# Attention inner loop: the max subtraction on VectorE and the exponentials on ScalarE handle score groups in pairs, with the lead between engines adjusted

A Trainium2 kernel in raw Bass, reviewed for correctness before it was run.

## The reference

~~~python
import numpy as np
import jax
import jax.numpy as jnp
def _softmax(x, axis=-1):
    return jax.nn.softmax(x, axis=axis)
def _gelu(x):
    return jax.nn.gelu(x, approximate=True)
def _silu(x):
    return jax.nn.silu(x)
def _sigmoid(x):
    return jax.nn.sigmoid(x)
def _layernorm(x, axis=-1, eps=1e-5):
    m = jnp.mean(x, axis=axis, keepdims=True)
    v = jnp.var(x, axis=axis, keepdims=True)
    return (x - m) / jnp.sqrt(v + eps)
def _scatter_add(tgt, idx, src, axis=0):
    return tgt.at[idx].add(src)
def _segment_sum(src, seg, n):
    return jax.ops.segment_sum(src, seg, n)
kernel_name = 'mk_conv_preact_d1_conv_nchw256_61aab5'
def setup_inputs(seed: int = 0):
    np.random.seed(seed)
    _w = jnp.asarray
    def _rec_inputs():
        import jax
        import jax.numpy as jnp
        _gk = jax.random.key(seed)
        x = -0.0002928 + 1 * jax.random.normal(jax.random.fold_in(_gk, 1), (4, 256, 64, 64), jnp.float32)
        return x
    x = _rec_inputs()
    def _L0_conv_setup():
        import jax, jax.numpy as jnp
        import numpy as np
        B, C, H, W = (4, 256, 64, 64)
        CQ = C // 4
        key = jax.random.key(seed)
        k1, k2, k3, k4, k5 = jax.random.split(key, 5)
        x = jax.random.normal(k1, (B, C, H, W), dtype=jnp.float32)
        Wq = jax.random.normal(k2, (CQ, C), dtype=jnp.float32) * (1.0 / np.sqrt(C))
        Wk = jax.random.normal(k3, (CQ, C), dtype=jnp.float32) * (1.0 / np.sqrt(C))
        Wv = jax.random.normal(k4, (C, C), dtype=jnp.float32) * (1.0 / np.sqrt(C))
        gamma = jax.random.normal(k5, (1,), dtype=jnp.float32)
        return {'x': x, 'Wq': Wq, 'Wk': Wk, 'Wv': Wv, 'gamma': gamma}
    _L0_conv_all = _L0_conv_setup()
    _L0_conv_in = {k: v for k, v in _L0_conv_all.items() if k in ('Wq', 'Wk', 'Wv', 'gamma', )}
    del _L0_conv_all
    return {
        "x": x,
        "L0_conv_Wq": _L0_conv_in["Wq"],
        "L0_conv_Wk": _L0_conv_in["Wk"],
        "L0_conv_Wv": _L0_conv_in["Wv"],
        "L0_conv_gamma": _L0_conv_in["gamma"],
    }
def reference(x, L0_conv_Wq, L0_conv_Wk, L0_conv_Wv, L0_conv_gamma):
    import jax
    import jax.numpy as jnp
    def _L0_conv_ref(x, Wq, Wk, Wv, gamma):
        import jax, jax.numpy as jnp
        import numpy as np
        B, C, H, W = (4, 256, 64, 64)
        CQ = C // 4
        size = x.shape
        xf = x.reshape(size[0], size[1], -1)
        f = jnp.einsum('qc,bcn->bqn', Wq, xf)
        g = jnp.einsum('qc,bcn->bqn', Wk, xf)
        h = jnp.einsum('vc,bcn->bvn', Wv, xf)
        scores = jnp.einsum('bqn,bqm->bnm', f, g)
        beta = jax.nn.softmax(scores, axis=1)
        o = jnp.einsum('bvn,bnm->bvm', h, beta)
        out = gamma[0] * o + xf
        return out.reshape(size)
    def _gn(v, G=32, eps=1e-5):
        B_, C_, H_, W_ = v.shape
        g = v.reshape(B_, G, C_ // G, H_, W_)
        m = jnp.mean(g, axis=(2, 3, 4), keepdims=True)
        s = jnp.var(g, axis=(2, 3, 4), keepdims=True)
        return ((g - m) / jnp.sqrt(s + eps)).reshape(v.shape)
    def _ln_c(v, eps=1e-6):
        m = jnp.mean(v, axis=1, keepdims=True)
        s = jnp.var(v, axis=1, keepdims=True)
        return (v - m) / jnp.sqrt(s + eps)
    def _ln_t(v, eps=1e-5):
        m = jnp.mean(v, axis=-1, keepdims=True)
        s = jnp.var(v, axis=-1, keepdims=True)
        return (v - m) / jnp.sqrt(s + eps)
    def _to_tokens(v):
        B_, C_, H_, W_ = v.shape
        return v.reshape(B_, C_, H_ * W_).transpose(0, 2, 1)
    def _from_tokens(t, like):
        B_, C_, H_, W_ = like.shape
        return t.transpose(0, 2, 1).reshape(B_, C_, H_, W_)
    x = x + _L0_conv_ref(_gn(x), L0_conv_Wq, L0_conv_Wk, L0_conv_Wv, L0_conv_gamma)
    return x
_drawn_inputs = setup_inputs
def setup_inputs(seed=0):
    import zlib
    import numpy as np
    out = dict(_drawn_inputs(seed))
    spreads = {}
    factors = {}
    for name, (base, spread) in spreads.items():
        noise = np.random.default_rng([zlib.crc32(name.encode()), seed]).standard_normal(out[name].shape)
        drawn = base * np.exp(spread * noise) if base else spread * noise
        out[name] = jnp.asarray(drawn.astype(out[name].dtype))
    for name, factor in factors.items():
        out[name] = (out[name] * factor).astype(out[name].dtype)
    return out
~~~

## The kernel before

This version passed the check below.

~~~python
import concourse.bass as bass
from concourse import mybir
from contextlib import ExitStack
def groupnorm_attention(nc, x, wqT, wkT, wvT, gamma, out):
    f32, f16, i32 = mybir.dt.float32, mybir.dt.float16, mybir.dt.int32
    ALU, ACT, AX = mybir.AluOpType, mybir.ActivationFunctionType, mybir.AxisListType
    BATCH, C, N = x.shape
    P = 128
    H = C // P
    CQ = wqT.shape[1]
    M = 256
    CPB = N // M
    K = BATCH * CPB
    T = N // P
    GT = 4
    G = T // GT
    GW = GT * M
    MB2 = M // P
    RING = 4
    FGW = 512
    NFG = N // FGW
    NPC = 4
    PC = N // NPC
    VW = 528
    VL0 = 264
    GN = 8
    NG = 32 // GN
    QP = 32
    NQ = P // QP
    NB = M // QP
    CONSTS = 3 + 1 + 2 * NQ - 1
    EPS = 1e-5
    SHIFT = 8.0
    RSQRT_GUESS = 0x5F3759DF
    COEF = 23
    SUB_LEAD = 4
    EXP_LEAD = 3
    FG_FIRST = CPB - 3
    OB = 3
    STAT_FIRST = 1
    COEFS_AT = 5
    NORM_FIRST = 7
    assert 2 * CQ == P and C == H * P and G == NFG == 8 and MB2 == 2 and CPB == 16
    MID, END = 0, 1
    FG_AT = {place: i for i, place in enumerate(
        [(FG_FIRST, g, END) for g in range(7)] + [(FG_FIRST + 1, 0, END)])}
    V_AT = {place: i for i, place in enumerate([(CPB - 1, g, END) for g in range(7)])}
    V_LATE = {place: len(V_AT) + i for i, place in enumerate(
        [(0, 0, END), (0, 1, MID), (0, 1, END), (0, 2, END), (0, 3, MID), (0, 3, END), (0, 4, END),
         (0, 5, MID), (0, 5, END)])}
    NV = 2 * G
    assert len(FG_AT) == NFG and len(V_AT) + len(V_LATE) == NV
    xv = x.rearrange("b (h p) n -> b p h n", p=P)
    ov = out.rearrange("b (h p) n -> b p h n", p=P)
    with ExitStack() as ctx:
        def sb(name, shape, dt):
            return ctx.enter_context(nc.sbuf_tensor(name, shape, dt))
        def sem(name):
            return ctx.enter_context(nc.semaphore(name))
        F1 = sb("F1", [P, N], f16)
        GG = sb("GG", [P, 2, N], f16)
        G1, GL = GG[:, 0, :], GG[:, 1, :]
        V = sb("V", [P, T * VW], f16)
        XH = sb("XH", [P, H, N], f16)
        XL = sb("XL", [P, H, N], f16)
        wqkh = sb("wqkh", [P, H, P + CQ], f16)
        wqkl = sb("wqkl", [P, H, P + CQ], f16)
        wvh = sb("wvh", [P, H, C], f16)
        wvl = sb("wvl", [P, H, C], f16)
        gam = sb("gam", [P, 1], f32)
        ident = sb("ident", [P, P], f32)
        SC = sb("SC", [P, 2 * T * M], f32)
        x0 = SC[:, T * M:2 * T * M].rearrange("p (h n) -> p h n", h=H)
        wqk = SC[:, 0:H * (P + CQ)].rearrange("p (h q) -> p h q", h=H)
        wv = SC[:, H * (P + CQ):H * (P + CQ + C)].rearrange("p (h v) -> p h v", h=H)
        PH = sb("PH", [P, RING, GW], f16)
        PL = sb("PL", [P, RING, GW], f16)
        OSB = sb("OSB", [P, MB2, C], f32)
        OT = sb("OT", [P, H, MB2, NQ, QP], f32)
        ATT = sb("ATT", [P, H, MB2, NQ, QP], f32)
        RES = sb("RES", [P, 2, H, M], f32)
        xin = sb("xin", [P, H, PC], f32)
        xres = sb("xres", [P, H, M], f32)
        XM = sb("XM", [P, GW], f32)
        MT = sb("MT", [P, GW], f32)
        mxs = sb("mxs", [P, NQ, NB], f32)
        mxc = sb("mxc", [P, NB], f32)
        place = sb("place", [P, NQ, NB], f32)
        alike = sb("alike", [P, P], f32)
        rden = sb("rden", [P, MB2], f32)
        stats = sb("stats", [P, H, NPC * 2, 6], f32)
        mv = sb("mv", [P, H, 2], f32)
        cm = sb("cm", [P, 32], f32)
        cv = sb("cv", [P, 32], f32)
        tm = sb("tm", [P, NG, GN], f32)
        tv = sb("tv", [P, NG, GN], f32)
        gvar = sb("gvar", [P, NG], f32)
        gt = sb("gt", [P, NG], f32)
        bm = sb("bm", [P, NG, GN], f32)
        br = sb("br", [P, NG, GN], f32)
        nmean = sb("nmean", [P, 32], f32)
        nrstd = sb("nrstd", [P, 32], f32)
        rscale = sb("rscale", [P, 2, H], f32)
        rbias = sb("rbias", [P, 2, H], f32)
        O = ctx.enter_context(nc.psum_tensor("O", [P, OB, 512], f32))
        S = ctx.enter_context(nc.psum_tensor("S", [P, 2, GW], f32))
        MB = ctx.enter_context(nc.psum_tensor("MB", [P, 512], f32))
        mxq = MB[:, M:M + NB]
        gmean = MB[:, M + 32:M + 32 + NG]
        gr = MB[:, M + 64:M + 64 + NG]
        gd = MB[:, M + 96:M + 96 + 32].rearrange("p (a b) -> p a b", a=NG)
        gd2 = MB[:, M + 128:M + 128 + 32].rearrange("p (a b) -> p a b", a=NG)
        w_in = sem("w_in")
        x0_in = [sem(f"x0_in{i}") for i in range(NPC)]
        xin_in = sem("xin_in")
        xres_in = sem("xres_in")
        out_stored = [sem("out_stored0"), sem("out_stored1")]
        consts = sem("consts")
        places = sem("places")
        w_split = sem("w_split")
        w_hi = sem("w_hi")
        xin_read = sem("xin_read")
        x0_measured = sem("x0_measured")
        coef_step = sem("coef_step")
        coefs_ready = sem("coefs_ready")
        res_coefs = sem("res_coefs")
        xn_ready = sem("xn_ready")
        xh_ready = sem("xh_ready")
        xl_ready = [sem("xl_ready0"), sem("xl_ready1")]
        fg_ready = sem("fg_ready")
        fg_hi = sem("fg_hi")
        fg_done = sem("fg_done")
        g_in = [sem(f"g_in{i}") for i in range(NFG)]
        v_ready = sem("v_ready")
        v_hi = sem("v_hi")
        v_done = sem("v_done")
        s_ready = sem("s_ready")
        s_stored = sem("s_stored")
        s_maxed = sem("s_maxed")
        mx_turned = sem("mx_turned")
        mxq_ready = sem("mxq_ready")
        mxs_ready = sem("mxs_ready")
        mx_shared = sem("mx_shared")
        mxc_ready = sem("mxc_ready")
        mb_ready = sem("mb_ready")
        sub_ready = sem("sub_ready")
        exp_done = sem("exp_done")
        pl_ready = sem("pl_ready")
        weighed = sem("weighed")
        rden_ready = sem("rden_ready")
        osb_ready = sem("osb_ready")
        ot_ready = sem("ot_ready")
        osb_turned = sem("osb_turned")
        att_in = [sem(f"att_in{i}") for i in range(NQ)]
        res_ready = sem("res_ready")
        out_ready = sem("out_ready")
        last_ready = sem("last_ready")
        block = ctx.enter_context(nc.Block())
        def sc(s):
            k, g = divmod(s, G)
            first = (k % 2) * T * M + g * GW
            return SC[:, first:first + GW]
        def piece(p):
            return slice(p * PC, (p + 1) * PC)
        def halves(u):
            top, bottom = slice(0, CQ), slice(CQ, P)
            return (bottom, top) if u % 2 else (top, bottom)
        def bank(k, m):
            return O[:, (MB2 * k + m) % OB, :]
        def spare(k):
            return O[:, (MB2 * k + 2) % OB, :]
        def next_v(k, g, at):
            b, j = divmod(k, CPB)
            if (j, g, at) in V_AT and b + 1 < BATCH:
                return (b + 1) * NV + V_AT[j, g, at]
            if (j, g, at) in V_LATE and b > 0:
                return b * NV + V_LATE[j, g, at]
            return None
        def next_fg(k, g, at):
            b, j = divmod(k, CPB)
            if (j, g, at) in FG_AT and b + 1 < BATCH:
                return (b + 1) * NFG + FG_AT[j, g, at]
            return None
        @block.sync
        def _(sp):
            for q in range(NPC):
                sp.dma_start(x0[:, :, piece(q)], xv[0, :, :, piece(q)]).then_inc(x0_in[q], 16)
            sp.dma_start(wqk[:, :, 0:CQ], wqT.rearrange("(h p) q -> p h q", p=P)).then_inc(w_in, 16)
            sp.dma_start(wqk[:, :, CQ:P], wkT.rearrange("(h p) q -> p h q", p=P)).then_inc(w_in, 16)
            sp.dma_start(wqk[:, :, P:P + CQ], wqT.rearrange("(h p) q -> p h q", p=P)).then_inc(w_in, 16)
            sp.dma_start(wv[:, :, :], wvT.rearrange("(h p) v -> p h v", p=P)).then_inc(w_in, 16)
            sp.dma_start(gam[:, :], gamma).then_inc(w_in, 16)
            def residual_input(k):
                b, j = divmod(k, CPB)
                sp.dma_start(xres[:, :, :], xv[b, :, :, j * M:(j + 1) * M]).then_inc(xres_in, 16)
            def store(k):
                b, j = divmod(k, CPB)
                if k == K - 1:
                    sp.wait_ge(last_ready, 1)
                else:
                    sp.wait_ge(out_ready, k + 1)
                sp.dma_start(ov[b, :, :, j * M:(j + 1) * M], RES[:, k % 2, :, :]).then_inc(out_stored[k % 2], 16)
            def regroup(k):
                sp.wait_ge(osb_turned, k + 1)
                if k > 0:
                    sp.wait_ge(out_ready, k)
                for q in range(NQ):
                    for i in range(NQ):
                        sp.dma_start(ATT[q * QP:(q + 1) * QP, :, :, i, :],
                                     OT[i * QP:(i + 1) * QP, :, :, q, :]).then_inc(att_in[q], 16)
            def load(b, p):
                sp.dma_start(xin[:, :, :], xv[b, :, :, piece(p)]).then_inc(xin_in, 16)
            def double_g(u):
                f, g = halves(u)
                n = slice(u % NFG * FGW, (u % NFG + 1) * FGW)
                sp.wait_ge(fg_done, u + 1)
                sp.dma_start(GG[f, :, n], GG[g, :, n]).then_inc(g_in[u % NFG], 16)
            residual_input(0)
            for u in range(NFG):
                double_g(u)
            for k in range(K):
                b, j = divmod(k, CPB)
                if k > 0:
                    regroup(k - 1)
                    store(k - 1)
                if k + 1 < K:
                    sp.wait_ge(res_ready, k + 1)
                    residual_input(k + 1)
                if b + 1 < BATCH:
                    p = j - STAT_FIRST + 1
                    if 0 <= p < NPC:
                        if p > 0:
                            sp.wait_ge(xin_read, b * NPC + p)
                        elif b > 0:
                            sp.wait_ge(xl_ready[1], NPC * (b + 1))
                            sp.wait_ge(xl_ready[0], NPC * (b + 1))
                        load(b + 1, p)
                    p = j - NORM_FIRST + 1
                    if j == STAT_FIRST + NPC - 1:
                        sp.wait_ge(xin_read, (b + 1) * NPC)
                        load(b + 1, 0)
                    elif 0 < p < NPC:
                        sp.wait_ge(xl_ready[1], NPC * (b + 1) + p)
                        load(b + 1, p)
                    for place, i in FG_AT.items():
                        if place[0] == j:
                            double_g((b + 1) * NFG + i)
            store(K - 1)
            for parity in range(2):
                sp.wait_ge(out_stored[parity], 16 * K // 2)
        @block.gpsimd
        def _(pool):
            pool.memset(V[:, :].rearrange("p (t w) -> p t w", w=VW)[:, :, C:C + 1], 1.0).then_inc(consts, 1)
            pool.memset(ident[:, :], 0.0).then_inc(consts, 1)
            pool.wait_ge(consts, 2)
            pool.affine_select(out=ident[:, :], in_=ident[:, :], compare_op=ALU.not_equal, fill=1.0,
                               base=0, pattern=[[-1, P]], channel_multiplier=1).then_inc(consts, 1)
            pool.memset(alike[:, :], 0.0).then_inc(consts, 1)
            for i, shift in enumerate(range(QP - P, P, QP)):
                pool.wait_ge(consts, 4 + i)
                pool.affine_select(out=alike[:, :], in_=alike[:, :], compare_op=ALU.not_equal, fill=1.0,
                                   base=shift, pattern=[[-1, P]], channel_multiplier=1).then_inc(consts, 1)
            for q in range(NPC):
                pool.wait_ge(xh_ready, 2 * q + 2)
                pool.tensor_tensor(XL[:, 1, piece(q)], x0[:, 1, piece(q)], XH[:, 1, piece(q)],
                                   ALU.subtract).then_inc(xl_ready[1], 1)
            def low_weights(s):
                pool.wait_ge(exp_done, s + 1)
                pool.tensor_tensor(PL[:, s % RING, :], sc(s), PH[:, s % RING, :], ALU.subtract).then_inc(pl_ready, 1)
            def residual(k):
                b = k // CPB
                pool.wait_ge(res_coefs, b + 1)
                pool.wait_ge(xres_in, 16 * (k + 1))
                if k >= 2:
                    pool.wait_ge(out_stored[k % 2], 16 * (k // 2))
                for h in range(H):
                    r = pool.tensor_scalar(RES[:, k % 2, h, :], xres[:, h, :], rscale[:, b % 2, h:h + 1],
                                           rbias[:, b % 2, h:h + 1], ALU.mult, ALU.add)
                r.then_inc(res_ready, 1)
            def add_attention(k):
                for q in range(NQ):
                    pool.wait_ge(att_in[q], 16 * NQ * (k + 1))
                pool.wait_ge(res_ready, k + 1)
                flat = "p h m q n -> p (h m q n)"
                r = RES[:, k % 2, :, :].rearrange("p h n -> p (h n)")
                pool.tensor_tensor(r, r, ATT[:, :, :, :, :].rearrange(flat), ALU.add).then_inc(out_ready, 1)
            def low_input(b, p):
                for h in range(H):
                    pool.wait_ge(xh_ready, 2 * (NPC * b + p) + h + 1)
                    pool.tensor_tensor(XL[:, h, piece(p)], xin[:, h, :], XH[:, h, piece(p)],
                                       ALU.subtract).then_inc(xl_ready[h], 1)
            for s in range(EXP_LEAD):
                low_weights(s)
            for n in range(K * G):
                k, g = divmod(n, G)
                b, j = divmod(k, CPB)
                if n + EXP_LEAD < K * G:
                    low_weights(n + EXP_LEAD)
                if g == 4:
                    residual(k)
                if g == 5 and k > 0:
                    add_attention(k - 1)
                if g == 6 and b + 1 < BATCH and NORM_FIRST <= j < NORM_FIRST + NPC:
                    low_input(b + 1, j - NORM_FIRST)
        @block.tensor
        def _(pe):
            mm = nc.tensor.matmul
            def project_fg(u, o):
                b, i = divmod(u, NFG)
                for h in range(H):
                    pe.wait_ge(xl_ready[h], b * NPC + i // 2 + 1)
                n = slice(i * FGW, (i + 1) * FGW)
                w = slice(i % 2 * CQ, i % 2 * CQ + P)
                for h in range(H):
                    mm(o, wqkh[:, h, w], XH[:, h, n], start=h == 0, stop=False)
                    mm(o, wqkl[:, h, w], XH[:, h, n], start=False, stop=False)
                    m = mm(o, wqkh[:, h, w], XL[:, h, n], start=False, stop=h == H - 1)
                m.then_inc(fg_ready, 1)
            def project_v(u, bank):
                for i in range(2):
                    t = u % NV * 2 + i
                    o = bank[:, i * C:(i + 1) * C]
                    for h in range(H):
                        xh, xl = XH[:, h, t * P:(t + 1) * P], XL[:, h, t * P:(t + 1) * P]
                        mm(o, xh, wvh[:, h, :], start=h == 0, stop=False)
                        mm(o, xh, wvl[:, h, :], start=False, stop=False)
                        m = mm(o, xl, wvh[:, h, :], start=False, stop=h == H - 1)
                m.then_inc(v_ready, 1)
            def scores(q):
                k, g = divmod(q, G)
                cols = slice((k % CPB) * M, (k % CPB + 1) * M)
                def rows(a, i):
                    t = (g + a) * GT + i
                    return slice(t * P, (t + 1) * P)
                def to(a, i):
                    return S[:, a, i * M:(i + 1) * M]
                for a in range(2):
                    if q > 0:
                        pe.wait_ge(s_maxed, q)
                        pe.wait_ge(s_stored, q - 1 + a)
                    for i in (0, 2):
                        mm(to(a, i), F1[:, rows(a, i)], G1[:, cols], start=True, stop=False)
                for i in (0, 2, 1, 3):
                    for a, half in enumerate((slice(0, CQ), slice(CQ, P))):
                        mm(to(a, i), F1[half, rows(a, i)], GL[half, cols], start=i % 2 == 1, stop=i % 2 == 0)
                for a in range(2):
                    for i in (1, 3):
                        m = mm(to(a, i), F1[:, rows(a, i)], G1[:, cols], start=False, stop=True)
                    m.then_inc(s_ready, 1)
            def weigh(n, m):
                k, g = divmod(n, G)
                o = bank(k, m)
                for i in range(GT):
                    t = g * GT + i
                    vh = V[:, t * VW:t * VW + C + 1]
                    vl = V[:, t * VW + VL0:t * VW + VL0 + C]
                    cols = slice(i * M + m * P, i * M + (m + 1) * P)
                    mm(o[:, 0:C + 1], PH[:, n % RING, cols], vh, start=t == 0, stop=False)
                    mm(o[:, 0:C], PH[:, n % RING, cols], vl, start=False, stop=False)
                    w = mm(o[:, 0:C + 1], PL[:, n % RING, cols], vh, start=False, stop=t == T - 1)
                if m == MB2 - 1:
                    w.then_inc(weighed, 1)
            def share_maxima(c, o):
                pe.wait_ge(mxs_ready, c + 1)
                mm(o[:, 0:NQ * NB], alike[:, :], mxs[:, :, :].rearrange("p i j -> p (i j)"),
                   start=True, stop=True).then_inc(mx_shared, 1)
            def turn_output(k):
                pe.wait_ge(osb_ready, MB2 * (k + 1))
                for h in range(H):
                    for m in range(MB2):
                        r = nc.tensor.transpose(spare(k)[:, h * M + m * P:h * M + (m + 1) * P],
                                                OSB[:, m, h * P:(h + 1) * P], ident[:, :])
                r.then_inc(ot_ready, 1)
            pe.wait_ge(consts, CONSTS)
            pe.wait_ge(w_split, 2)
            for i in range(NFG):
                if i >= OB:
                    pe.wait_ge(fg_done, i - OB + 1)
                project_fg(i, O[:, i % OB, :])
                if i % 2 == 1 and i >= 3:
                    pe.wait_ge(fg_done, i - 1)
                    if i == 3:
                        pe.wait_ge(g_in[0], 16)
                    scores((i // 2 - 1) * 2)
            pe.wait_ge(fg_done, NFG)
            scores(G - 2)
            for u in range(NV):
                if u >= 2:
                    pe.wait_ge(v_done, u - 1)
                project_v(u, O[:, u % 2, :])
                if u % 2 == 1 and u < G:
                    scores(G + u - 1)
                if u == 8:
                    share_maxima(0, O[:, 2, :])
            def extra(k, g, at):
                u = next_fg(k, g, at)
                if u is not None:
                    pe.wait_ge(osb_ready, MB2 * k)
                    pe.wait_ge(fg_done, u)
                    project_fg(u, spare(k))
                u = next_v(k, g, at)
                if u is not None:
                    pe.wait_ge(osb_ready, MB2 * k)
                    pe.wait_ge(v_done, u)
                    project_v(u, spare(k))
            for n in range(K * G):
                k, g = divmod(n, G)
                b, j = divmod(k, CPB)
                if g % 2 == 0 and k + 2 < K:
                    nb, i = divmod(k + 2, CPB)
                    if i == 0:
                        pe.wait_ge(fg_done, nb * NFG + g + 2)
                    if g == 0 and i % 2 == 0:
                        pe.wait_ge(g_in[i // 2], 16 * (nb + 1))
                    if g == 4:
                        pe.wait_ge(mxc_ready, k + 2)
                    scores(n + 2 * G)
                pe.wait_ge(pl_ready, n + 1)
                if g == 0:
                    if k == 0:
                        pe.wait_ge(mxc_ready, 1)
                    if j == FG_FIRST + 1 and b + 1 < BATCH:
                        pe.wait_ge(fg_done, (b + 1) * NFG + 7)
                    if j == FG_FIRST + 2 and b + 1 < BATCH:
                        pe.wait_ge(fg_done, (b + 2) * NFG)
                if j == 0:
                    pe.wait_ge(v_done, b * NV + max(2 * g + 2, len(V_AT)) if b else NV)
                if g == 0 and j == 1:
                    pe.wait_ge(v_done, (b + 1) * NV)
                weigh(n, 0)
                extra(k, g, MID)
                if g == 3 and k + 1 < K:
                    read = min(n + 2 * G + 1, K * G)
                    pe.wait_ge(s_stored, read)
                    pe.wait_ge(s_maxed, read)
                    share_maxima(k + 1, S[:, 0, :])
                if g == 0 and k > 0:
                    pe.wait_ge(osb_ready, MB2 * (k - 1) + 1)
                weigh(n, 1)
                extra(k, g, END)
            turn_output(K - 1)
        @block.scalar
        def _(act):
            def store(q):
                act.wait_ge(s_ready, q + 1)
                if q % 2 == 1:
                    act.wait_ge(s_maxed, q)
                if q >= 2 * G:
                    act.wait_ge(pl_ready, q - 2 * G + 1)
                nc.scalar.activation(sc(q), S[:, q % 2, :], ACT.Copy).then_inc(s_stored, 1)
            def exps(s):
                act.wait_ge(sub_ready, s + 1)
                if s >= RING:
                    act.wait_ge(weighed, s - RING + 1)
                nc.scalar.activation(PH[:, s % RING, :], sc(s), ACT.Exp, bias=SHIFT)
                nc.scalar.activation(sc(s), sc(s), ACT.Exp, bias=SHIFT).then_inc(exp_done, 1)
            def round_fg(u, o):
                f, g = halves(u)
                n = slice(u % NFG * FGW, (u % NFG + 1) * FGW)
                act.wait_ge(fg_ready, u + 1)
                nc.scalar.copy(F1[f, n], o[f, :])
                nc.scalar.copy(G1[g, n], o[g, :]).then_inc(fg_hi, 1)
            def round_v(u, o):
                first = u % NV * 2 * VW
                vh = V[:, first:first + 2 * VW].rearrange("p (t w) -> p t w", w=VW)[:, :, 0:C]
                act.wait_ge(v_ready, u + 1)
                nc.scalar.copy(vh, o.rearrange("p (t c) -> p t c", c=C)).then_inc(v_hi, 1)
            def extra(k, g, at):
                u = next_fg(k, g, at)
                if u is not None:
                    round_fg(u, spare(k))
                u = next_v(k, g, at)
                if u is not None:
                    round_v(u, spare(k))
            act.wait_ge(w_in, 80)
            nc.scalar.copy(wqkh[:, :, :], wqk[:, :, :])
            nc.scalar.copy(wvh[:, :, :], wv[:, :, :]).then_inc(w_hi, 1)
            for q in range(NPC):
                for h in range(H):
                    act.wait_ge(xn_ready, H * q + h + 1)
                    nc.scalar.copy(XH[:, h, piece(q)], x0[:, h, piece(q)]).then_inc(xh_ready, 1)
            for i in range(NFG):
                round_fg(i, O[:, i % OB, :])
                if i % 2 == 1 and i >= 3:
                    if i == 3:
                        for h in range(H):
                            act.wait_ge(xl_ready[h], NPC)
                    store(i - 3)
                    store(i - 2)
            store(G - 2)
            store(G - 1)
            for u in range(NV):
                round_v(u, O[:, u % 2, :])
                if u % 2 == 1 and u < G:
                    store(G + u - 1)
                    store(G + u)
            for s in range(EXP_LEAD):
                exps(s)
            for n in range(K * G):
                k, g = divmod(n, G)
                b, j = divmod(k, CPB)
                if n + EXP_LEAD < K * G:
                    exps(n + EXP_LEAD)
                if g % 2 == 0 and k + 2 < K:
                    store(n + 2 * G)
                    store(n + 2 * G + 1)
                extra(k, g, MID)
                extra(k, g, END)
                if g in (4, 6) and b + 1 < BATCH and NORM_FIRST <= j < NORM_FIRST + NPC:
                    p, h = j - NORM_FIRST, g // 2 - 2
                    act.wait_ge(xn_ready, H * ((b + 1) * NPC + p) + h + 1)
                    nc.scalar.copy(XH[:, h, piece(p)], xin[:, h, :]).then_inc(xh_ready, 1)
        @block.vector
        def _(dve):
            ve = nc.vector
            def stepper(n, before):
                done = [n * COEF + before]
                def step(ins):
                    done[0] += 1
                    ins.then_inc(coef_step, 1)
                    dve.wait_ge(coef_step, done[0])
                return step
            def group_means(n):
                step = stepper(n, 0)
                for h in range(H):
                    last = ve.bn_aggr(mv[:, h, :], stats[:, h, :, :].rearrange("p a b -> p (a b)"))
                step(last)
                ve.tensor_copy(cm[:, 0:H], mv[:, :, 0])
                step(ve.tensor_copy(cv[:, 0:H], mv[:, :, 1]))
                flat = "p a b -> p (a b)"
                ve.transpose(tm[:, :, :].rearrange(flat), cm[:, :])
                step(ve.transpose(tv[:, :, :].rearrange(flat), cv[:, :]))
                step(ve.tensor_reduce(gmean, tm[:, :, :], axis=AX.X, op=ALU.add))
                step(ve.tensor_scalar(gmean, gmean, 1.0 / GN, None, ALU.mult))
            def group_variances(n):
                step = stepper(n, 5)
                spread = gmean.unsqueeze(2).to_broadcast([P, NG, GN])
                ve.tensor_copy(bm[:, :, :], spread)
                step(ve.tensor_tensor(gd, tm[:, :, :], spread, ALU.subtract))
                step(ve.tensor_copy(tm[:, :, :], gd))
                step(ve.tensor_tensor(gd2, tm[:, :, :], gd, ALU.mult))
                step(ve.tensor_tensor(tv[:, :, :], tv[:, :, :], gd2, ALU.add))
                step(ve.tensor_reduce(gvar[:, :], tv[:, :, :], axis=AX.X, op=ALU.add))
                step(ve.tensor_scalar(gvar[:, :], gvar[:, :], 1.0 / GN, EPS, ALU.mult, ALU.add))
            def newton(step):
                step(ve.tensor_tensor(gt[:, :], gvar[:, :], gr, ALU.mult))
                step(ve.scalar_tensor_tensor(gt[:, :], gt[:, :], -0.5, gr, ALU.mult, ALU.mult))
                step(ve.scalar_tensor_tensor(gr, gt[:, :], 1.5, gr, ALU.add, ALU.mult))
            def guess_roots(n):
                step = stepper(n, 11)
                step(ve.tensor_scalar(gt[:, :].bitcast(i32), gvar[:, :].bitcast(i32), 1, None,
                                      ALU.logical_shift_right))
                step(ve.tensor_scalar(gr.bitcast(i32), gt[:, :].bitcast(i32), -1.0, float(RSQRT_GUESS),
                                      ALU.mult, ALU.add))
                newton(step)
            def finish_roots(n):
                step = stepper(n, 16)
                newton(step)
                newton(step)
            def spread_coefficients(n):
                step = stepper(n, 22)
                flat = "p a b -> p (a b)"
                ve.transpose(nmean[:, :], bm[:, :, :].rearrange(flat))
                step(ve.tensor_copy(br[:, :, :], gr.unsqueeze(2).to_broadcast([P, NG, GN])))
                ve.transpose(nrstd[:, :], br[:, :, :].rearrange(flat)).then_inc(coefs_ready, 1)
                dve.wait_ge(coefs_ready, n + 1)
                ve.tensor_scalar(rscale[:, n % 2, :], nrstd[:, 0:H], 1.0, None, ALU.add)
                ve.scalar_tensor_tensor(rbias[:, n % 2, :], nmean[:, 0:H], -1.0, nrstd[:, 0:H],
                                        ALU.mult, ALU.mult).then_inc(res_coefs, 1)
            def normalise(buf, h):
                return ve.tensor_scalar(buf, buf, nmean[:, h:h + 1], nrstd[:, h:h + 1], ALU.subtract, ALU.mult)
            def maximum(q):
                c, g = divmod(q, G)
                scores = S[:, q % 2, :]
                dve.wait_ge(s_ready, q + 1)
                if g == 0:
                    return
                if g == 1:
                    dve.wait_ge(s_stored, q)
                    if c > 0:
                        dve.wait_ge(mx_turned, c)
                    ve.tensor_tensor(XM[:, :], scores, sc(q - 1), ALU.max).then_inc(s_maxed, 2)
                    return
                if q % 2 == 0:
                    dve.wait_ge(s_stored, q + 1)
                dve.wait_ge(s_maxed, q + 1 if q % 2 == 0 else q - 1)
                ve.tensor_tensor(XM[:, :], scores, XM[:, :], ALU.max).then_inc(s_maxed, 1)
            def turn_maxima(c):
                dve.wait_ge(s_maxed, G * (c + 1))
                if c > 0:
                    dve.wait_ge(mxq_ready, c)
                ve.transpose(MT[:, :], XM[:, :]).then_inc(mx_turned, 1)
            def quadrant_maxima(c):
                dve.wait_ge(mx_turned, c + 1)
                ve.tensor_reduce(mxq, MT[:, :].rearrange("p (i j n) -> p j i n", i=GT, j=NB), axis=AX.XY,
                                 op=ALU.max).then_inc(mxq_ready, 1)
                dve.wait_ge(mxq_ready, c + 1)
                if c == 0:
                    dve.wait_ge(places, 2)
                else:
                    dve.wait_ge(mx_shared, c)
                ve.tensor_tensor(mxs[:, :, :], place[:, :, :], mxq.unsqueeze(1).to_broadcast([P, NQ, NB]),
                                 ALU.mult).then_inc(mxs_ready, 1)
            def column_maxima(c, o):
                dve.wait_ge(mx_shared, c + 1)
                if c > 0:
                    dve.wait_ge(mb_ready, c)
                ve.tensor_reduce(mxc[:, :], o[:, 0:NQ * NB].rearrange("p (i j) -> p j i", i=NQ), axis=AX.X,
                                 op=ALU.max).then_inc(mxc_ready, 1)
            def spread_maxima(c):
                dve.wait_ge(mxc_ready, c + 1)
                if c > 0:
                    dve.wait_ge(sub_ready, c * G)
                ve.transpose(MB[:, 0:M], mxc[:, :].unsqueeze(2).to_broadcast([P, NB, QP])).then_inc(mb_ready, 1)
            def subtract(s):
                k = s // G
                dve.wait_ge(mb_ready, k + 1)
                dve.wait_ge(s_stored, s + 1)
                tile = sc(s).rearrange("p (i m) -> p i m", i=GT)
                ve.tensor_tensor(tile, tile, MB[:, 0:M].unsqueeze(1).to_broadcast([P, GT, M]),
                                 ALU.subtract).then_inc(sub_ready, 1)
            def low_fg(u, o):
                f, g = halves(u)
                n = slice(u % NFG * FGW, (u % NFG + 1) * FGW)
                dve.wait_ge(fg_hi, u + 1)
                ve.tensor_tensor(F1[g, n], o[f, :], F1[f, n], ALU.subtract)
                ve.tensor_tensor(GL[g, n], o[g, :], G1[g, n], ALU.subtract).then_inc(fg_done, 1)
            def low_v(u, o):
                first = u % NV * 2 * VW
                group = V[:, first:first + 2 * VW].rearrange("p (t w) -> p t w", w=VW)
                dve.wait_ge(v_hi, u + 1)
                ve.tensor_tensor(group[:, :, VL0:VL0 + C], o.rearrange("p (t c) -> p t c", c=C),
                                 group[:, :, 0:C], ALU.subtract).then_inc(v_done, 1)
            def extra(k, g, at):
                u = next_fg(k, g, at)
                if u is not None:
                    low_fg(u, spare(k))
                u = next_v(k, g, at)
                if u is not None:
                    low_v(u, spare(k))
            def divide(k):
                dve.wait_ge(weighed, (k + 1) * G)
                for m in range(MB2):
                    r = ve.reciprocal(rden[:, m:m + 1], bank(k, m)[:, C:C + 1])
                r.then_inc(rden_ready, 1)
            def scale_output(k):
                dve.wait_ge(rden_ready, k + 1)
                if k > 0:
                    dve.wait_ge(osb_turned, k)
                for m in range(MB2):
                    ve.tensor_scalar(OSB[:, m, :], bank(k, m)[:, 0:C], rden[:, m:m + 1], gam[:, :],
                                     ALU.mult, ALU.mult).then_inc(osb_ready, 1)
            def turn_blocks(k):
                dve.wait_ge(osb_ready, MB2 * (k + 1))
                if k > 0:
                    for q in range(NQ):
                        dve.wait_ge(att_in[q], 16 * NQ * k)
                ve.transpose(OT[:, :, :, :, :].rearrange("p h m q n -> p h m (q n)"),
                             OSB[:, :, :].rearrange("p m (h c) -> p h m c", h=H)).then_inc(osb_turned, 1)
            def add_residual(k):
                dve.wait_ge(res_ready, k + 1)
                dve.wait_ge(ot_ready, 1)
                ve.tensor_tensor(RES[:, k % 2, :, :], spare(k).rearrange("p (h m) -> p h m", h=H),
                                 RES[:, k % 2, :, :], ALU.add).then_inc(last_ready, 1)
            ve.memset(place[:, :, :], 0.0).then_inc(places, 1)
            dve.wait_ge(places, 1)
            for i in range(NQ):
                last = ve.memset(place[i * QP:(i + 1) * QP, i, :], 1.0)
            last.then_inc(places, 1)
            ve.memset(cm[:, :], 0.0)
            ve.memset(cv[:, :], 1.0)
            for q in range(NPC):
                dve.wait_ge(x0_in[q], 16)
                for a in range(2 * q, 2 * q + 2):
                    for h in range(H):
                        last = ve.bn_stats(stats[:, h, a, :], x0[:, h, a * 512:(a + 1) * 512])
            last.then_inc(x0_measured, 1)
            dve.wait_ge(x0_measured, 1)
            group_means(0)
            group_variances(0)
            guess_roots(0)
            finish_roots(0)
            spread_coefficients(0)
            for q in range(NPC + 1):
                if q < NPC:
                    for h in range(H):
                        normalise(x0[:, h, piece(q)], h).then_inc(xn_ready, 1)
                if q > 0:
                    dve.wait_ge(xh_ready, 2 * q)
                    ve.tensor_tensor(XL[:, 0, piece(q - 1)], x0[:, 0, piece(q - 1)], XH[:, 0, piece(q - 1)],
                                     ALU.subtract).then_inc(xl_ready[0], 1)
                if q == 0:
                    dve.wait_ge(w_hi, 1)
                    ve.tensor_tensor(wqkl[:, :, :], wqk[:, :, :], wqkh[:, :, :], ALU.subtract).then_inc(w_split, 1)
                    ve.tensor_tensor(wvl[:, :, :], wv[:, :, :], wvh[:, :, :], ALU.subtract).then_inc(w_split, 1)
            for i in range(NFG):
                low_fg(i, O[:, i % OB, :])
                if i % 2 == 1 and i >= 3:
                    maximum(i - 2)
                    maximum(i - 3)
            maximum(G - 1)
            maximum(G - 2)
            turn_maxima(0)
            for u in range(NV):
                low_v(u, O[:, u % 2, :])
                if u % 2 == 1 and u < G:
                    maximum(G + u)
                    maximum(G + u - 1)
                if u == 5:
                    quadrant_maxima(0)
                if u == G - 1:
                    turn_maxima(1)
                if u == 10:
                    column_maxima(0, O[:, 2, :])
                    spread_maxima(0)
            for s in range(SUB_LEAD):
                subtract(s)
            for n in range(K * G):
                k, g = divmod(n, G)
                b, j = divmod(k, CPB)
                if g == 0 and k > 0:
                    divide(k - 1)
                    scale_output(k - 1)
                if g % 2 == 0 and k + 2 < K:
                    maximum(n + 2 * G + 1)
                if n + SUB_LEAD < K * G:
                    subtract(n + SUB_LEAD)
                if g % 2 == 0 and k + 2 < K:
                    maximum(n + 2 * G)
                if g == 7 and k + 2 < K:
                    turn_maxima(k + 2)
                if g == 1 and k > 0:
                    turn_blocks(k - 1)
                if g == 1 and k + 1 < K:
                    quadrant_maxima(k + 1)
                if g == 3 and k + 1 < K:
                    column_maxima(k + 1, S[:, 0, :])
                    spread_maxima(k + 1)
                extra(k, g, MID)
                extra(k, g, END)
                if g in (3, 5) and b + 1 < BATCH:
                    part = g // 2 - 1
                    if STAT_FIRST <= j < STAT_FIRST + NPC:
                        p = j - STAT_FIRST
                        dve.wait_ge(xin_in, 16 * (2 * NPC * b + p + 1))
                        for h in range(H):
                            last = ve.bn_stats(stats[:, h, 2 * p + part, :], xin[:, h, part * 512:(part + 1) * 512])
                        if part == 1:
                            last.then_inc(xin_read, 1)
                    if NORM_FIRST <= j < NORM_FIRST + NPC:
                        p = j - NORM_FIRST
                        dve.wait_ge(xin_in, 16 * (2 * NPC * b + NPC + p + 1))
                        normalise(xin[:, part, :], part).then_inc(xn_ready, 1)
                if b + 1 < BATCH:
                    if (j, g) == (COEFS_AT, 3):
                        dve.wait_ge(xin_read, (b + 1) * NPC)
                        group_means(b + 1)
                    if (j, g) == (COEFS_AT, 5):
                        group_variances(b + 1)
                    if (j, g) == (COEFS_AT, 7):
                        guess_roots(b + 1)
                    if (j, g) == (COEFS_AT + 1, 3):
                        finish_roots(b + 1)
                    if (j, g) == (COEFS_AT + 1, 5):
                        spread_coefficients(b + 1)
            divide(K - 1)
            scale_output(K - 1)
            add_residual(K - 1)
def kernel(**inputs):
    import numpy as np
    import concourse.bacc as bacc
    from concourse.bass_utils import run_bass_kernel_spmd
    f32 = mybir.dt.float32
    x = np.ascontiguousarray(inputs["x"])
    b, c, hh, ww = x.shape
    arrays = {
        "x": x.reshape(b, c, hh * ww),
        "wqT": np.ascontiguousarray(np.transpose(inputs["L0_conv_Wq"])),
        "wkT": np.ascontiguousarray(np.transpose(inputs["L0_conv_Wk"])),
        "wvT": np.ascontiguousarray(np.transpose(inputs["L0_conv_Wv"])),
        "gamma": np.ascontiguousarray(np.broadcast_to(np.asarray(inputs["L0_conv_gamma"]).reshape(1, 1), (128, 1))),
    }
    nc = bacc.Bacc("TRN2", target_bir_lowering=False, num_devices=1)
    args = [nc.dram_tensor(n, a.shape, f32, kind="ExternalInput").ap() for n, a in arrays.items()]
    out = nc.dram_tensor("out", (b, c, hh * ww), f32, kind="ExternalOutput").ap()
    groupnorm_attention(nc, *args, out)
    r = run_bass_kernel_spmd(nc, [arrays], core_ids=[0])
    return r.results[0]["out"].reshape(b, c, hh, ww)
~~~

## The change

The softmax stage handled one 1024-column score group per VectorE subtract and per ScalarE half-precision exponential. This version joins two neighbouring groups of the score buffer into one 2048-column instruction for each of those steps, which halves the fixed per-instruction cost. The fp32 exponential stays one instruction per group, so that GpSimd can start on the low parts early. Semaphore targets, prologues and the exponential lead are adapted to pairs.

~~~diff
--- before.py
+++ after.py
@@ -33,9 +33,9 @@
     SHIFT = 8.0
     RSQRT_GUESS = 0x5F3759DF
     COEF = 23
     SUB_LEAD = 4
-    EXP_LEAD = 3
+    EXP_LEAD = 2
     FG_FIRST = CPB - 3
     OB = 3
     STAT_FIRST = 1
     COEFS_AT = 5
@@ -159,8 +159,12 @@
         def sc(s):
             k, g = divmod(s, G)
             first = (k % 2) * T * M + g * GW
             return SC[:, first:first + GW]
+        def sc2(s):
+            k, g = divmod(s, G)
+            first = (k % 2) * T * M + g * GW
+            return SC[:, first:first + 2 * GW]
         def piece(p):
             return slice(p * PC, (p + 1) * PC)
         def halves(u):
             top, bottom = slice(0, CQ), slice(CQ, P)
@@ -448,13 +452,15 @@
                 if q >= 2 * G:
                     act.wait_ge(pl_ready, q - 2 * G + 1)
                 nc.scalar.activation(sc(q), S[:, q % 2, :], ACT.Copy).then_inc(s_stored, 1)
             def exps(s):
-                act.wait_ge(sub_ready, s + 1)
+                act.wait_ge(sub_ready, s + 2)
                 if s >= RING:
-                    act.wait_ge(weighed, s - RING + 1)
-                nc.scalar.activation(PH[:, s % RING, :], sc(s), ACT.Exp, bias=SHIFT)
-                nc.scalar.activation(sc(s), sc(s), ACT.Exp, bias=SHIFT).then_inc(exp_done, 1)
+                    act.wait_ge(weighed, s - RING + 2)
+                nc.scalar.activation(PH[:, s % RING:s % RING + 2, :].rearrange("p r w -> p (r w)"), sc2(s),
+                                     ACT.Exp, bias=SHIFT)
+                for i in range(2):
+                    nc.scalar.activation(sc(s + i), sc(s + i), ACT.Exp, bias=SHIFT).then_inc(exp_done, 1)
             def round_fg(u, o):
                 f, g = halves(u)
                 n = slice(u % NFG * FGW, (u % NFG + 1) * FGW)
                 act.wait_ge(fg_ready, u + 1)
@@ -493,14 +499,13 @@
                 round_v(u, O[:, u % 2, :])
                 if u % 2 == 1 and u < G:
                     store(G + u - 1)
                     store(G + u)
-            for s in range(EXP_LEAD):
-                exps(s)
+            exps(0)
             for n in range(K * G):
                 k, g = divmod(n, G)
                 b, j = divmod(k, CPB)
-                if n + EXP_LEAD < K * G:
+                if n % 2 == 0 and n + EXP_LEAD < K * G:
                     exps(n + EXP_LEAD)
                 if g % 2 == 0 and k + 2 < K:
                     store(n + 2 * G)
                     store(n + 2 * G + 1)
@@ -614,12 +619,12 @@
                 ve.transpose(MB[:, 0:M], mxc[:, :].unsqueeze(2).to_broadcast([P, NB, QP])).then_inc(mb_ready, 1)
             def subtract(s):
                 k = s // G
                 dve.wait_ge(mb_ready, k + 1)
-                dve.wait_ge(s_stored, s + 1)
-                tile = sc(s).rearrange("p (i m) -> p i m", i=GT)
-                ve.tensor_tensor(tile, tile, MB[:, 0:M].unsqueeze(1).to_broadcast([P, GT, M]),
-                                 ALU.subtract).then_inc(sub_ready, 1)
+                dve.wait_ge(s_stored, s + 2)
+                tile = sc2(s).rearrange("p (i m) -> p i m", i=2 * GT)
+                ve.tensor_tensor(tile, tile, MB[:, 0:M].unsqueeze(1).to_broadcast([P, 2 * GT, M]),
+                                 ALU.subtract).then_inc(sub_ready, 2)
             def low_fg(u, o):
                 f, g = halves(u)
                 n = slice(u % NFG * FGW, (u % NFG + 1) * FGW)
                 dve.wait_ge(fg_hi, u + 1)
@@ -712,9 +717,9 @@
                     turn_maxima(1)
                 if u == 10:
                     column_maxima(0, O[:, 2, :])
                     spread_maxima(0)
-            for s in range(SUB_LEAD):
+            for s in range(0, SUB_LEAD, 2):
                 subtract(s)
             for n in range(K * G):
                 k, g = divmod(n, G)
                 b, j = divmod(k, CPB)
@@ -722,9 +727,9 @@
                     divide(k - 1)
                     scale_output(k - 1)
                 if g % 2 == 0 and k + 2 < K:
                     maximum(n + 2 * G + 1)
-                if n + SUB_LEAD < K * G:
+                if n % 2 == 0 and n + SUB_LEAD < K * G:
                     subtract(n + SUB_LEAD)
                 if g % 2 == 0 and k + 2 < K:
                     maximum(n + 2 * G)
                 if g == 7 and k + 2 < K:
~~~

## The check

The check is the build for the chip, then a run in the instruction-level simulator with its race detector on. The run must end, and the outputs must be finite and agree with the reference within bounds. The ways it can end:

A. it passes
B. a data race: two accesses to the same memory (SBUF, PSUM or DRAM) that nothing orders, a PSUM bank conflict among them
C. a semaphore race: a wait that different increments can meet, or an increment or clear that is not ordered with a wait and can change what the wait sees
D. deadlock or hang: instructions wait on each other for ever, whether the build finds the cycle, the simulator stops, or the run times out
E. NaN or inf turns up in an output or on the way
F. wrong values: finite, but they differ from the reference by more than the check allows
G. a read of memory that was never written or still holds another tile's data, or an access out of bounds
H. the build refuses the kernel: no space, an operand or instruction that the hardware rules do not allow, or a check of the builder such as low-precision accumulation
I. the chip stops the program with an error

## The review, before the run

Constants used below: K = 64, G = 8, K*G = 512 groups, GW = 1024, RING = 4. Pairs always start at an even `s`.

**Indices and shapes.** `subtract` is called with 0 and 2, then with `n + 4` for even `n` up to 506, so the last pair is 510–511. `exps` is called with 0, then with `n + 2` for even `n` up to 508, again ending at 510–511. An even `s` has g at most 6, so `sc2(s)` never crosses the boundary between the two halves of `SC`. `s % RING` is 0 or 2, so `PH[:, s % RING:s % RING + 2, :]` stays inside the ring and is contiguous. The operands are [128, 2048] on ScalarE and [128, 8, 256] on VectorE, with `MB` as the only PSUM input. Safe.

**sub_ready.** Each pair adds 2, so the count after `subtract(s)` is s+2, which is what `exps` waits for. `spread_maxima(c)` waits for `c * G`. It runs at g = 3 of chunk c−1, and that chunk's last pair (6, 7) was subtracted at g = 2, so the count is already 8c. The `MB` overwrite stays ordered. The first pair of the next chunk is subtracted at g = 4, after `mb_ready`.

**s_stored.** The pair waits for s+2, so both groups are in `SC`. At loop step n this is n+6, while ScalarE has stored n+16 groups by the end of step n−2. The prologue stores 16.

**PH ring.** `exps(s)` overwrites the slots of groups s−4 and s−3. `act.wait_ge(weighed, s - RING + 2)` requires groups up to s−3 to be weighed. For s = 4 that is 2, and for s = 6 it is 4. GpSimd's reads of those slots precede `pl_ready`, which precedes `weighed`. The PL slots are covered by the same chain.

**exp_done.** The two fp32 activations each add 1, so the counts are s+1 and s+2, matching `pool.wait_ge(exp_done, s + 1)`. The paired PH activation precedes both on the in-order ScalarE queue; the old code relied on the same fact. Its read of both groups also comes before either in-place overwrite.

**Reuse of SC.** `store(q)` waits for `pl_ready` at q−15, so `low_weights(q - 16)` has read the slot. This is unchanged.

**Deadlock: the place that deserves the least trust.** `EXP_LEAD` is also used by GpSimd, so `low_weights` now runs one step less ahead.
- At even step n, ScalarE needs `sub_ready` n+4, which VectorE gives at step n−2. It needs `weighed` n, which needs `pl_ready` n, hence exponentials from step n−4.
- `store(n + 17)` needs `pl_ready` n+2. That is `low_weights(n + 1)`, issued at GpSimd step n−1, and its exponential ran at ScalarE step n−2.
- GpSimd may be held at g = 6 in `low_input`, which waits for `xh_ready` from the end of ScalarE's same step m. That step needs at most `low_weights(m + 1)`, issued at GpSimd step m−1. There is no cycle.
- `residual(k)` at g = 4 needs `store(k - 2)` and `residual_input(k)`, both released by events of chunk k−1. `add_attention(k - 1)` at g = 5 needs `turn_blocks(k - 1)` from VectorE at g = 1. Neither needs a later `low_weights`.
- VectorE at even n waits in `maximum(n + 17)` for `scores(n + 16)` and, at g = 0, for `store(n + 16)`. The `exps(n + 2)` ahead of that store needs, besides `weighed` n, only the pair subtracted at VectorE step n−2.
- PE's `weigh(n)` at even n needs `exps(n)` from ScalarE step n−2, which needs `weighed` n−2. That is earlier PE work.

**PSUM.** The longer subtract reads only the `MB` bank, which no engine other than VectorE touches. S and O traffic keeps its old waits.

**Numerics.** Every element gets the same subtraction, exponentials and rounding. SBUF allocation is unchanged.

**Tail.** GpSimd's last `low_weights` is 511 at n = 509. All counts reach 512.

A 95%, B 1.5%, C 0.5%, D 1.5%, E 0.2%, F 0.5%, G 0.3%, H 0.4%, I 0.1%.

Forecast: A

## The result

The version failed with a data race.

~~~text
RaceCondition: Single-core race (core 0)
WRITE(SC) without proper synchronization with prior op READ(SC) which is Activation instruction #59, but this WRITE is only synchronized with Activation instructions through #58.
Prior Instruction I-23079 : ACT Activation wait:S[sub_ready]>=2 out=[dt.float16@PH_set:[[4096, 128], [1, 2048]]] in=[dt.float32@SC_set:[[16384, 128], [1, 2048]], 8, 1, 0] func=ActivationFunctionType.Exp 
Current Instruction I-23080 : ACT Activation out=[dt.float32@SC_set:[[16384, 128], [1, 1024]]] in=[dt.float32@SC_set:[[16384, 128], [1, 1024]], 8, 1, 0] func=ActivationFunctionType.Exp  update:S[exp_done]++1
~~~

## The repair

A later version passed the same check. Against the failing version:

~~~diff
--- before.py
+++ after.py
@@ -458,8 +458,7 @@
                     act.wait_ge(weighed, s - RING + 2)
                 nc.scalar.activation(PH[:, s % RING:s % RING + 2, :].rearrange("p r w -> p (r w)"), sc2(s),
                                      ACT.Exp, bias=SHIFT)
-                for i in range(2):
-                    nc.scalar.activation(sc(s + i), sc(s + i), ACT.Exp, bias=SHIFT).then_inc(exp_done, 1)
+                nc.scalar.activation(sc2(s), sc2(s), ACT.Exp, bias=SHIFT).then_inc(exp_done, 2)
             def round_fg(u, o):
                 f, g = halves(u)
                 n = slice(u % NFG * FGW, (u % NFG + 1) * FGW)
~~~

## Why

The fault is in `exps`. One ScalarE activation reads both groups through `sc2(s)` and writes `PH`. The loop `for i in range(2):` then rewrites `sc(s + i)` in place, 1024 columns at a time. The first activation carries no `then_inc`, and no `act.wait_ge` stands between it and the loop. Nothing in the code signals that its read has finished before the first in-place write.

The message can be placed exactly. I-23079 waits for `sub_ready` at least 2, and `s + 2` equals 2 only for `s = 0`, so this is `exps(0)`. The read is `[1, 2048]` of `SC` and the write, I-23080, is `[1, 1024]`.

Instruction #59 can be counted out on ScalarE:
- Two weight copies and eight `XH` copies make 10.
- Eight `round_fg` calls of two copies each bring it to 26.
- Six stores at i = 3, 5 and 7, and two more after the loop, bring it to 34.
- Sixteen `round_v` copies and eight stores among them bring it to 58.

Number 59 is therefore the `PH` activation of `exps(0)`, and #58 is the copy of `round_v(15)`. That copy raises `v_hi`, `low_v(15)` waits for it on VectorE, and `subtract(0)` follows and raises `sub_ready`. ScalarE's wait on `sub_ready` thus proves completion through #58. No semaphore covers #59.

The old code had no semaphore at this point either: it read `sc(s)` into `PH`, then rewrote `sc(s)` in place. It passed. The difference is that its read and its overwrite used the same 1024-column pattern. The repair makes them equal again, `sc2(s)` in both, and it passes. Three runs therefore agree with a checker that accepts an unsignalled same-engine overwrite when it repeats the pattern just read, and refuses one that covers only part of it. The exact rule is not shown. "Same pattern" and "the write covers the whole read" fit equally well. A longer read alone is not the cause, since the repaired version reads 2048 columns too.

The repairing change is the single activation on `sc2(s)`. `then_inc(exp_done, 2)` goes with it: one instruction now stands for two groups, and `low_weights` still waits for `s + 1`, so an increment of 1 would leave GpSimd short. The price is that the first group's low part starts only when the pair is done.

The repair adds no wait and no completion signal. It returns to the form of overlap that the check accepted before, rather than ordering the two instructions by semaphore. Whether it cures a real hazard or only satisfies the check is not settled by these runs. An explicit order would be a `then_inc` on the `PH` activation and an `act.wait_ge` before the loop, which would keep the per-group exponentials (not run).

The paired `subtract`, `sc2` itself, the `sub_ready`, `s_stored` and `weighed` targets, the prologues and `EXP_LEAD = 2` do not by themselves cause the failure. The repair leaves them all as they were, and that version passes. The message names only the first in-place write. The second, on `sc(s + 1)`, also covers only part of that read, but no printed message reports it.

## On a chip

No harm on a chip is shown, and it looks unlikely: the Trainium skill, "PSUM — Partial Sum Buffer", says ScalarE's queue is strict FIFO, and the in-place exponential can write an element only after its own read, which comes behind the earlier instruction in that queue. No page measures a later instruction overwriting what an earlier instruction on the same engine reads, however, and the skill's VectorE page does report stale data for unsignalled same-engine reads after writes, so safety is inferred and not established.

## The review in hindsight

The review looked at the right pair of instructions and closed it too early. The step was: "The paired PH activation precedes both on the in-order ScalarE queue; the old code relied on the same fact. Its read of both groups also comes before either in-place overwrite." It took queue order as enough for the race detector, and the old pass as proof. The old pass covered a narrower case, in which `sc(s)` was both the pattern read and the pattern overwritten.

The diff shows the new case directly: a 2048-column read through `sc2(s)`, followed by 1024-column writes through `sc(s + i)`, with no `then_inc` on the reader. The file also shows how overwrites on one engine are guarded elsewhere. `spread_maxima` waits with `dve.wait_ge(sub_ready, c * G)` before VectorE overwrites `MB`, which VectorE itself read, and `column_maxima` waits for `mb_ready` before overwriting `mxc`. The review counted the first of these and found it ordered, but did not ask for the same on ScalarE. Its distrust went to deadlock, and B received 1.5%.

Its `sub_ready`, `weighed` and `s_stored` counts, its ring arithmetic and its deadlock trace rest on lines that the passing repair keeps, apart from the line that raises `exp_done`.

## What to carry to other kernels

When neighbouring instructions are merged into a wider one, compare its access pattern with that of every unsignalled instruction next to it on the same engine. A pair that passed the race detector with equal read and overwrite patterns can fail once only one of the two is widened. Widening both and adjusting the increment to match passed the check here, but adds no ordering by semaphore; giving the reader its own increment and a wait before the overwrite would order the two explicitly (not run here). A pass of the earlier version vouches only for the patterns it had.
